# A change to a kernel

A Trainium2 kernel in raw Bass. Each change is traced through the code before it is run; then its result is given, and at the end why.

## The kernel

This version passes the check below. Parts that the changes do not touch are left out, as marked.

~~~python
from contextlib import ExitStack
import concourse.bass as bass
from concourse import mybir
P = 128
ALU = mybir.AluOpType
ACT = mybir.ActivationFunctionType
AX = mybir.AxisListType
F32 = mybir.dt.float32
F32R = mybir.dt.float32r
BF16 = mybir.dt.bfloat16
U32 = mybir.dt.uint32
NEG = -1.0e30
TAKEN = -3.0e38
RING = 2
WSLOTS = 4
# ... lines 16 to 19 left out
    cut = next((e * expert_rows for e in range(1, experts + 1) if lo < e * expert_rows < hi), lo + 64)
    return [(0, cut - lo, min(lo // expert_rows, experts)), (cut - lo, P, min(cut // expert_rows, experts))]
def macaron_kernel(nc, a, out):
    NBATCH, SEQ, C = a["L0_attn_x"].shape
    KT = C // P
# ... lines 25 to 27 left out
    HEADS = C // a["L0_attn_Wk"].shape[1]
    HD = a["L0_attn_Wk"].shape[1]
    SCALE = float(HD) ** -0.5
# ... lines 31 to 42 left out
    DI, NST = a["L1_attn_A_log"].shape
    DXB = 128
    XH = DXB // NST
    REP = DI // DXB
    JT = DI // P
    OZ, OX, OB, OC = 0, DI, 2 * DI, 2 * DI + DXB
    WIN = OC + DI
    TAPS = a["L1_attn_conv_w"].shape[1]
    REC = 2 * KT * P + C
    assert (SEQ, C, KT, NT, HD, NST, JT, REP, H1, TOP0) == (512, 256, 2, 4, 16, 16, 4, 4, 64, 2)
    with ExitStack() as ctx:
# ... lines 54 to 66 left out
        iwh = sb("iwh", [P, RING, SEQ], F32R)
        iwl = sb("iwl", [P, RING, SEQ], F32R)
        bqh = sb("bqh", [2 * NST, JT, SEQ], F32R)
        bql = sb("bql", [2 * NST, JT, SEQ], F32R)
        sel_b = sb("sel_b", [2 * NST, NST, P], F32R)
        sel_c = sb("sel_c", [P, NST, P], F32R)
        w_in = sb("w_in", [P, KT, WIN])
        w_dtin = sb("w_dtin", [P, KT, P])
        w_dt = sb("w_dt", [P, DI])
        w_out = sb("w_out", [P, JT, C])
        wq = sb("wq", [P, KT, C])
        wk = sb("wk", [P, KT, HPT, HD])
        wv = sb("wv", [P, KT, HD])
        wo = sb("wo", [P, KT, C])
# ... lines 81 to 91 left out
        conv_w = sb("conv_w", [P, JT, TAPS])
        conv_b = sb("conv_b", [P, JT])
        dt_b = sb("dt_b", [P, JT])
        d_skip = sb("d_skip", [P, JT])
        a_neg = sb("a_neg", [P, JT, NST])
# ... lines 97 to 110 left out
        XPAD = SEQ + TAPS - 1
        ARENA = RING * XPAD + (NBATCH * KT + 6 * RING + DECAYS + 3) * SEQ
        arena = sb("arena", [P, ARENA])
        wts = [sq[:, c, 1, :] for c in range(RING)]
        def region(at, *dims):
# ... lines 116 to 119 left out
            v = arena[:, at:at + n]
# ... lines 121 to 123 left out
            return v, at + n
        stage, o = region(0, WSLOTS, 3, C)
        st_in, o = region(o, 10, C)
        st_dtin, o = region(o, C)
        st_dt, o = region(o, JT, P)
        st_out, o = region(o, KT, DI)
        st_g0, o = region(o, C)
        st_g1, o = region(o, C)
        outbuf = region(0, 16, C)[0]
# ... lines 133 to 138 left out
        osb, o = region(o, NT, C)
        oT, o = region(o, KT, SEQ)
        est0, o = region(o, RING, 3, C)
        att_end = o
        est1 = sq[:, :, :, :].rearrange("p r k s -> p (r k s)")[:, 0:RING * 3 * C].rearrange("p (u w c) -> p u w c", u=RING, w=3)
# ... lines 144 to 148 left out
        zg, o = region(0, RING, SEQ)
        xpad, o = region(o, RING, XPAD)
        xact, o = region(o, RING, SEQ)
# ... lines 152 to 160 left out
        xns, o = region(o, NBATCH, KT, SEQ)
        assert o == ARENA
        convd = sq[:, :, :, :].rearrange("p r k s -> p (r k s)").rearrange("p (g n) -> p g n", n=P)
        dtx = xpad[:, :, TAPS - 1:XPAD]
        bh_all = xnh[:, :, :, :].rearrange("p r k s -> p (r k) s")
        bl_all = xnl[:, :, :, :].rearrange("p r k s -> p (r k) s")
        dt_in = xn[:, :, :, :].rearrange("p r k s -> p (r k) s")
        ps = ctx.enter_context(nc.psum_tensor("ps", [P, 8, SEQ], F32))
# ... lines 169 to 215 left out
        x_updated = sem("x_updated")
# ... lines 217 to 236 left out
        dt_in_kept = sem("dt_in_kept")
        bq_in = [sem(f"bq_in{j}") for j in range(JT)]
        proj_ready = sem("proj_ready")
        proj_taken = sem("proj_taken")
# ... lines 241 to 250 left out
        c_lo = sem("c_lo")
        b_spread = sem("b_spread")
        c_spread = sem("c_spread")
# ... lines 254 to 258 left out
        y_gated = sem("y_gated")
        y_out = sem("y_out")
        stored = sem("stored")
        past_sp, past_pool, past_pe, past_dve = (sem(f"past_{e}") for e in ("sp", "pool", "pe", "dve"))
# ... lines 263 to 267 left out
        F0A, ATT, F0B, F1A, SSM, F1B = range(6)
        ROUTED = {F0A: 0, F0B: 1, F1A: 2, F1B: 3}
        TILES = {F0A: TILES0, F0B: TILES0, F1A: TILES1, F1B: TILES1}
        FFNS = [F0A, F0B, F1A, F1B]
        PAIRS_OF = NBATCH // 2
        NCONST = 25
        D0 = 18
        D1 = 15
        def tiles_before(layer, pr):
            return sum(PAIRS_OF * TILES[f] for f in FFNS if f < layer) + pr * TILES[layer]
        def slot_uses(layer, s):
            return len([t for t in range(TILES[layer]) if t % WSLOTS == s])
        def slot_count(layer, pr, s):
            return sum(PAIRS_OF * slot_uses(f, s) for f in FFNS if f < layer) + pr * slot_uses(layer, s)
        def ring_uses(layer, s):
            return len([t for t in range(TILES[layer]) if t % RING == s])
        def ring_count(layer, pr, s):
            return sum(PAIRS_OF * ring_uses(f, s) for f in FFNS if f < layer) + pr * ring_uses(layer, s)
        def dve_route_before(layer, chunk):
            n = 0
            for f in FFNS:
                if f < layer:
                    n = n + NBATCH * (D0 if f in (F0A, F0B) else D1)
            return n + chunk * (D0 if layer in (F0A, F0B) else D1)
        def ROUTED_EXP(layer, chunk):
            return ROUTED[layer] * NBATCH + chunk
        def x_before(layer):
# ... lines 295 to 304 stand in the diff
        def weight_pieces(g):
            if g == TILES0:
                return [(0, H1, a["L1_ffn_sh_gate_w"], a["L1_ffn_sh_up_w"], a["L1_ffn_sh_down_w"])]
            found, r, end = [], g * P, min(g * P + P, ROWS0)
            up, down = a["L0_ffn_up_w"], a["L0_ffn_down_w"]
            shared, sdown = a["L0_ffn_shared_gw"], a["L0_ffn_shared_dw"]
            while r < end:
                e = min(r // H0, E0)
                i = r - e * H0
                m = min((H0 if e < E0 else HS) - i, end - r)
                if e < E0:
                    w = up[e, i:i + m, :], up[e, H0 + i:H0 + i + m, :], down[e, :, i:i + m]
                else:
                    w = shared[HS + i:HS + i + m, :], shared[i:i + m, :], sdown[:, i:i + m]
                found.append((r - g * P, r - g * P + m, *w))
                r += m
            return found
        def padding(g):
            return {TILES0 - 1: ROWS0 - P * (TILES0 - 1), NPREP - 1: H1}.get(g, P)
        def stage_count(g):
            return 48 * sum(len(weight_pieces(x)) for x in range(g % WSLOTS, g + 1, WSLOTS))
        @block.sync
        def _(sp):
            xr = a["L0_attn_x"].rearrange("b (t p) c -> p (b t) c", p=P)
            sp.dma_start(xnat[:, :].rearrange("p (t c) -> p t c", c=C), xr[:, 0:8, :]).then_inc(x_loaded, 16)
            sp.dma_start(xnat2[:, :].rearrange("p (t c) -> p t c", c=C), xr[:, 8:16, :]).then_inc(x_loaded, 16)
# ... lines 331 to 357 left out
            sp.sem_inc(route_stored, 16 * RING)
            for s in range(WSLOTS):
                sp.sem_inc(e_stored[s], 16)
            def route_out(layer, c, chunk, routed):
                sp.wait_ge(route_kept, routed + 1)
                sp.sem_inc(past_sp, 1)
# ... lines 364 to 366 left out
            def load_record(layer, t, s, g):
                src = wrec0 if layer in (F0A, F0B) else wrec1
                sp.wait_ge(down_done, 2 * (g - WSLOTS + 1) + RING)
                sp.sem_inc(past_sp, 1)
                sp.dma_start(wslot[:, s, :, :].rearrange("p h w -> p (h w)").bitcast(F32), src[bass.ds(t, 1), :, :].rearrange("t p w -> (t p) w")).then_inc(wrec_in[s], 16)
            def load_routing(pr, r, g, pieces):
                sp.wait_ge(weighted, 2 * (g - RING + 1) + RING)
                sp.sem_inc(past_sp, 1)
# ... lines 375 to 377 left out
            def ffn(layer):
                n = TILES[layer]
                with sp.Fori(0, PAIRS_OF) as pr:
                    base = tiles_before(layer, pr)
                    sp.wait_ge(down_done, 2 * base + RING)
                    sp.sem_inc(past_sp, 1)
# ... lines 384 to 389 left out
                    sp.sem_inc(past_sp, 1)
# ... lines 391 to 409 left out
            def expert_records():
                gu, dp = a["L1_ffn_gu_w"], a["L1_ffn_dp_w"]
                sp.wait_ge(xn_ready, KT * NBATCH * (ATT + 1))
                with sp.Fori(0, PAIRS // WSLOTS) as h:
                    for u in range(WSLOTS):
                        E = WSLOTS * h + u
                        sp.wait_ge(e_turned, E + 1)
                        sp.sem_inc(past_sp, 1)
# ... lines 418 to 424 left out
                    for u in range(WSLOTS):
                        E = WSLOTS * h + u
                        sp.wait_ge(e_lo, E + 2)
                        sp.sem_inc(past_sp, 1)
# ... lines 429 to 432 left out
            def ssm():
                def move_b(b, j):
                    rows = slice(2 * NST * j, 2 * NST * (j + 1))
# ... lines 436 to 438 left out
                for j in range(JT):
                    move_b(0, j)
                sp.wait_ge(b_lo, NBATCH)
                with sp.Fori(0, NBATCH - 1) as b:
                    for j in range(JT):
                        sp.wait_ge(bx_done, STEPS * b + NST * (j + 1) + RING)
                        sp.sem_inc(past_sp, 1)
# ... lines 446 to 457 left out
        def turned_groups():
            groups = []
            for b in range(NBATCH):
                half = (xnat if b < 2 else xnat2).rearrange("p (t c) -> p t c", c=C)
# ... lines 462 to 464 left out
            for r in range(0, 10, 2):
                srcs = [(st_in[:, r + q, k * P:k * P + P], (2 * k + q) * P) for k in range(KT) for q in range(2)]
                whole = lambda v: v[:, 0:SEQ].rearrange("p (k n) -> p k n", k=KT)
                if r < JT:
                    copies = [(w_in[:, :, OZ + r * P:OZ + r * P + 2 * P], whole)]
                elif r == JT:
                    xrep = w_in[:, :, OX:OX + DI].rearrange("p k (h r n) -> p k h r n", h=XH, r=REP)
# ... lines 472 to 474 left out
                    copies.append((w_in[:, :, OB:OB + DXB], lambda v: whole(v)[:, :, P:2 * P]))
                else:
                    copies = [(w_in[:, :, OC + (r - 6) * P:OC + (r - 4) * P], whole)]
                groups.append((srcs, P, copies))
            groups.append(([(st_dtin[:, k * P:k * P + P], k * P) for k in range(KT)], P,
                           [(w_dtin[:, :, :], lambda v: v[:, 0:C].rearrange("p (k n) -> p k n", k=KT))]))
            groups.append(([(st_dt[:, j, :], j * P) for j in range(JT)], P, [(w_dt[:, :], lambda v: v[:, 0:DI])]))
            for h in range(2):
                srcs = [(st_out[:, k, (2 * h + j) * P:(2 * h + j + 1) * P], (2 * j + k) * P)
                        for j in range(2) for k in range(KT)]
                groups.append((srcs, P, [(w_out[:, 2 * h:2 * h + 2, :],
# ... lines 486 to 500 left out
        def _(pool):
            done = [0]
            def link(ins):
                done[0] += 1
                ins.then_inc(consts, 1)
                pool.wait_ge(consts, done[0])
            selt = arena[:, 8192:8192 + NST * P]
            selt_b = arena[:, 8192 + NST * P:8192 + 2 * NST * P]
# ... lines 509 to 511 left out
            link(pool.memset(ones[:], 1.0 / C))
# ... lines 513 to 526 left out
            link(pool.affine_select(out=selt.rearrange("p (n h m) -> p n h m", n=NST, h=HPT),
                                    in_=selt.rearrange("p (n h m) -> p n h m", n=NST, h=HPT),
                                    compare_op=ALU.not_equal, fill=1.0, base=0,
                                    pattern=[[1, NST], [NST, HPT], [0, NST]], channel_multiplier=-1))
            link(pool.tensor_copy(sel_c[:, :, :].rearrange("p n m -> p (n m)"), selt))
            link(pool.memset(selt_b, 0.0))
            link(pool.affine_select(out=selt_b.rearrange("p (n h m) -> p n h m", n=NST, h=2),
                                    in_=selt_b.rearrange("p (n h m) -> p n h m", n=NST, h=2),
                                    compare_op=ALU.not_equal, fill=1.0, base=0,
                                    pattern=[[1, NST], [NST, 2], [0, 64]], channel_multiplier=-1))
            link(pool.tensor_copy(sel_b[:, :, :].rearrange("p n m -> p (n m)"), selt_b[0:2 * NST, :]))
            assert done[0] == NCONST
# ... lines 539 to 546 left out
            pool.sem_inc(weighted, RING)
            pool.sem_inc(y_added, RING)
            pool.sem_inc(y_gated, 1)
# ... lines 550 to 566 left out
            def ssm():
                def times_x(N, r):
                    pool.wait_ge(proj_taken, JOBS * N + 3 + RING)
                    pool.wait_ge(dt_done, N + 1)
                    pool.tensor_tensor(dtx[:, r, :], dt[:, r, :], xact[:, r, :], ALU.mult).then_inc(dtx_done, 1)
                times_x(0, 0)
                with pool.Fori(0, NBATCH) as b:
                    for j in range(JT):
                        J, r = JT * b + j, j % RING
                        pool.wait_ge(skip_set, J + 1)
                        for n in range(NST):
                            s = STEPS * b + NST * j + n
                            pool.wait_ge(hc_done, s + 1 + RING)
                            pool.wait_ge(y_added, s + RING)
                            pool.tensor_tensor(xact[:, r, :], xact[:, r, :], hc[:, n % RING, :], ALU.add).then_inc(y_added, 1)
                            if n == POOL_AT["dtx"]:
                                times_x(J + 1, (j + 1) % RING)
                        pool.wait_ge(y_added, NST * J + NST + RING)
                        pool.tensor_tensor(xact[:, r, :], xact[:, r, :], zg[:, r, :], ALU.mult).then_inc(y_gated, 1)
            def attention():
                pool.wait_ge(xn_ready, KT * NBATCH * (ATT + 1))
                pool.tensor_copy(xn[:, 0, :, :], xns[:, 0, :, :]).then_inc(xn_copied, 1)
                with pool.Fori(0, NBATCH - 1) as b:
                    pool.wait_ge(qkv_ready, 4 * b + 4)
                    pool.sem_inc(past_pool, 1)
                    pool.tensor_copy(xn[:, 0, :, :], xns[:, b + 1, :, :]).then_inc(xn_copied, 1)
# ... lines 593 to 599 left out
        def _(pe):
            pe.wait_ge(consts, NCONST)
            for n, (srcs, rows, _) in enumerate(TURNED):
# ... lines 603 to 608 left out
                for src, at in srcs:
                    last = pe.transpose(ps[:, 4 + n % RING, at:at + rows], src, ident[0:rows, 0:rows])
                last.then_inc(m_turned, 1)
            for g in range(NPREP):
                s, bank = g % WSLOTS, 2 * (g % RING)
# ... lines 614 to 617 left out
                for w in range(2):
                    for k in range(KT):
                        pe.transpose(ps[:, bank, (2 * k + w) * P:(2 * k + w + 1) * P], stage[:, s, w, k * P:k * P + P], ident[:])
                for k in range(KT):
                    last = pe.transpose(ps[:, bank + 1, k * P:k * P + P], stage[:, s, 2, k * P:k * P + P], ident[:])
                last.then_inc(rec_turned, 1)
            pe.sem_inc(down_done, RING)
            pe.sem_inc(e_turned, WSLOTS)
            pe.sem_inc(c_spread, RING)
            pe.sem_inc(route_turned, 1)
            pe.sem_inc(prob_turned, RING)
            pe.sem_inc(pv_done, RING)
            def product(bank, pairs, start=True, stop=True):
                for n, (w, v) in enumerate(pairs):
                    last = pe.matmul(bank, w, v, start=start and n == 0, stop=stop and n == len(pairs) - 1)
                return last
            def normalise(layer, b, c, x_count):
                R = layer * NBATCH + b
                pe.wait_ge(x_updated, x_count + 1)
                product(ps[:, 4 + c, :], [(ones[:], xT[:, k, b, :]) for k in range(KT)]).then_inc(mean_ready, 1)
                return R
            def variance(R, c):
                pe.wait_ge(squared, R + 1)
                product(ps[:, 6 + c, :], [(ones[:], sq[:, c, k, :]) for k in range(KT)]).then_inc(var_ready, 1)
            def normalise_all(layer):
                for b in range(0, NBATCH, 2):
                    if b:
                        pe.wait_ge(centred, KT * (layer * NBATCH + b))
                    Rs = [normalise(layer, b + c, c, x_before(layer)) for c in range(2)]
# ... lines 647 to 650 left out
            def route(layer, R, c, routed):
                gw, E = (gw0, E0) if layer in (F0A, F0B) else (gw1, R1)
                pe.wait_ge(xn_ready, KT * (R + 1))
                for i in range(NT):
                    last = product(ps[:, 2 + c, i * E:i * E + E],
                                   [(xn[:, c, k, i * P:i * P + P], gw[:, k, :]) for k in range(KT)])
                last.then_inc(logits_ready, 1)
            def route_turn(layer, c, routed):
                rows = R0 if layer in (F0A, F0B) else R1
                pe.wait_ge(route_ready, routed + 2)
                for i in range(NT):
                    last = pe.transpose(ps[0:rows, c, i * P:i * P + P], wr[:, i, 0:rows], ident[:])
                last.then_inc(route_turned, 1)
            def gate_up(q, c, s):
                pe.wait_ge(silu_done, q + 1)
                for w, bank, free, ready in ((0, 4 + c, silu_done, gate_ready), (1, 6 + c, prod_done, up_ready)):
                    if w:
                        pe.wait_ge(prod_done, q + 1)
                    pairs = []
                    for k in range(KT):
                        at = slice((2 * k + w) * P, (2 * k + w + 1) * P)
                        pairs += [(wslot[:, s, 0, at], xnh[:, c, k, :]), (wslot[:, s, 0, at], xnl[:, c, k, :]),
                                  (wslot[:, s, 1, at], xnh[:, c, k, :])]
                    product(ps[:, bank, :], pairs).then_inc(ready, 1)
            def down(q, c, s, start=False, stop=False):
                pe.wait_ge(hid_lo, q + 1 + RING)
                for k in range(KT):
                    at = slice(2 * KT * P + k * P, 2 * KT * P + k * P + P)
                    for n, (w, v) in enumerate(((wslot[:, s, 0, at], iwh[:, c, :]), (wslot[:, s, 0, at], iwl[:, c, :]),
                                                (wslot[:, s, 1, at], iwh[:, c, :]))):
                        last = pe.matmul(ps[:, 2 * c + k, :], w, v, start=start and n == 0, stop=stop and n == 2,
                                         skip_group_check=True)
                last.then_inc(down_done, 1)
            def ffn(layer):
                n = TILES[layer]
                with pe.Fori(0, PAIRS_OF) as pr:
                    base = tiles_before(layer, pr)
                    Rs = [normalise(layer, 2 * pr + c, c, x_before(layer)) for c in range(2)]
                    for c in range(2):
                        variance(Rs[c], c)
                    pe.wait_ge(x_updated, x_before(layer) + 2 * KT * pr + 1)
# ... lines 692 to 718 left out
            def attention():
# ... lines 720 to 722 left out
                with pe.Fori(0, NBATCH) as b:
                    pe.wait_ge(xn_copied, b + 1)
                    product(ps[:, 2, :], [(wk[:, k, :, :].rearrange("p m d -> p (m d)"), xn[:, 0, k, :]) for k in range(KT)]).then_inc(qkv_ready, 1)
                    pe.wait_ge(e_lo, EPB * b + 1)
                    for m in range(KT):
                        product(ps[:, m, :], [(wq[:, k, m * P:m * P + P], xn[:, 0, k, :]) for k in range(KT)]).then_inc(qkv_ready, 1)
                    for i in range(NT):
                        last = product(ps[:, 3, i * HD:i * HD + HD],
                                       [(xn[:, 0, k, i * P:i * P + P], wv[:, k, :]) for k in range(KT)])
                    last.then_inc(qkv_ready, 1)
# ... lines 733 to 735 left out
                    def scores(u):
                        U = NU * b + u
                        pe.wait_ge(prob_ready, U + 1)
                        for i, h, at, n in UNITS[u]:
                            pe.matmul(ps[:, 4 + u % RING, at * P:(at + n) * P], qT[:, h // HPT, i * P:i * P + P],
                                      kpad[:, h % HPT, 0:n * P], start=True, stop=False)
                            last = pe.matmul(ps[:, 4 + u % RING, (at + n - 1) * P:(at + n) * P], identb[:], maskb[:],
                                             start=False, stop=True)
                        last.then_inc(score_ready, 1)
                    def turn(u):
# ... lines 746 to 748 left out
                        for m in range(NT):
                            last = pe.transpose(ps[:, 6 + u % RING, m * P:m * P + P], prob[:, u % RING, m * P:m * P + P], ident[:])
                        last.then_inc(prob_turned, 1)
                    def values(u):
                        U = NU * b + u
                        pe.wait_ge(probT_kept, U + 1 + RING)
                        for i, h, at, n in UNITS[u]:
                            col = (i % 2) * C + h * HD
                            last = product(ps[:, 2 + i // 2, col:col + HD],
                                           [(probT[:, u % RING, (at + m) * P:(at + m + 1) * P], vt[:, m, :]) for m in range(n)])
                        last.then_inc(pv_done, 1)
                    def turn_experts(i):
# ... lines 761 to 766 left out
                        for k in range(KT):
                            last = pe.transpose(ps[:, 1, k * P:k * P + P], estage[s][:, 2, k * P:k * P + P], ident[:])
                        last.then_inc(e_turned, 1)
                    for u in range(NU + 3):
                        if u < NU:
                            scores(u)
                        if u < NU and u % PER_PAIR == 1:
                            turn_experts(u // PER_PAIR)
                        if 2 <= u < NU + 2:
                            turn(u - 2)
                        if u >= 3:
                            values(u - 3)
                    pe.wait_ge(o_normed, 2 * (b + 1))
                    for m in range(KT):
                        for i in range(NT):
                            last = pe.transpose(ps[:, 4 + m, i * P:i * P + P], osb[:, i, m * P:m * P + P], ident[:])
                        last.then_inc(o_turned, 1)
                    pe.wait_ge(o_kept, KT * (b + 1))
                    for k in range(KT):
                        last = product(ps[:, 6 + k, :], [(wo[:, m, k * P:k * P + P], oT[:, m, :]) for m in range(KT)])
                    last.then_inc(attn_out, 1)
            def ssm():
                normalise_all(SSM)
                for b in range(NBATCH):
                    if b >= 2:
                        pe.wait_ge(b_lo, b - 1)
                        pe.wait_ge(dt_in_kept, b - 1)
# ... lines 794 to 832 stand in the diff
                            s = STEPS * b + NST * j + n
                            pe.wait_ge(bx_done, s + 1)
# ... lines 835 to 846 stand in the diff
            pe.wait_ge(small_loaded, 160)
            ffn(F0A)
            attention()
            ffn(F0B)
            ffn(F1A)
            ssm()
            ffn(F1B)
            pe.wait_ge(x_updated, x_before(6) + 1)
            for g in range(8):
                if g >= RING:
                    pe.wait_ge(out_kept, g - RING + 1)
                for i in range(2):
                    t = 2 * g + i
                    for k in range(KT):
                        last = pe.transpose(ps[:, g % RING, i * C + k * P:i * C + k * P + P],
                                            xT[:, k, t // NT, (t % NT) * P:(t % NT + 1) * P], ident[:])
                last.then_inc(out_turned, 1)
        @block.scalar
        def _(act):
            with nc.allow_non_contiguous_dma(reason="columns of 512 parameters, once"):
                act.dma_start(bias0[:], a["L0_ffn_gate_bias"].rearrange("(o e) -> o e", o=1).broadcast_to([P, E0])).then_inc(small_loaded, 16)
                act.dma_start(conv_w[:], a["L1_attn_conv_w"].rearrange("(j p) k -> p j k", p=P)).then_inc(small_loaded, 16)
                act.dma_start(conv_b[:], a["L1_attn_conv_b"].rearrange("(j p) -> p j", p=P)).then_inc(small_loaded, 16)
                act.dma_start(dt_b[:], a["L1_attn_dt_proj_b"].rearrange("(j p) -> p j", p=P)).then_inc(small_loaded, 16)
# ... lines 871 to 878 left out
            for g in range(NPREP):
                s, bank = g % WSLOTS, 2 * (g % RING)
# ... lines 881 to 883 left out
                act.activation(wslot[:, s, 0, :], ps[:, bank:bank + 2, :].rearrange("p k s -> p (k s)")[:, 0:REC],
                               ACT.Copy).then_inc(rec_hi, 1)
            act.sem_inc(silu_done, RING)
            act.sem_inc(proj_taken, RING)
            act.sem_inc(prob_ready, RING)
            def spread(layer, b, cs, into=None):
# ... lines 890 to 893 left out
                for c in cs:
                    act.wait_ge(var_ready, R[c] + 1)
                    act.activation(sq[:, c, 0, :], ps[:, 6 + c, :], ACT.Ln, bias=epsc[:, 0:1]).then_inc(log_done, 1)
# ... lines 897 to 900 left out
            def spread_all(layer):
                for b in range(0, NBATCH, 2):
                    if b:
                        act.wait_ge(xn_ready, KT * (layer * NBATCH + b))
                    spread(layer, b, (0, 1), [xns[:, b + c, :, :] for c in range(2)])
            def silu(q, c):
                act.wait_ge(gate_ready, q + 1)
                act.wait_ge(prod_done, q + 1)
                act.activation(gact[:, c, :], ps[:, 4 + c, :], ACT.Silu).then_inc(silu_done, 1)
            def hidden_hi(q, c):
                act.wait_ge(weighted, q + 1 + RING)
                act.wait_ge(down_done, q + 1)
                act.activation(iwh[:, c, :], iw[:, c, :], ACT.Copy).then_inc(hid_hi, 1)
            def ffn(layer):
                n = TILES[layer]
                with act.Fori(0, PAIRS_OF) as pr:
                    base = tiles_before(layer, pr)
                    R = spread(layer, 2 * pr, (0, 1))
                    for c in range(2):
                        act.wait_ge(xn_ready, KT * (R[c] + 1))
                        act.activation(xnh[:, c, :, :], xn[:, c, :, :], ACT.Copy).then_inc(xn_hi, 1)
# ... lines 922 to 932 left out
                    for c in range(2):
# ... lines 934 to 937 left out
                        act.activation(wts[c][0:rows, :], ps[0:rows, c, :], ACT.Copy).then_inc(route_kept, 1)
                    act.activation(tiny[:, 0:1], epsc[:, 0:1], ACT.Silu)
# ... lines 940 to 943 left out
            def attention():
                spread_all(ATT)
                with act.Fori(0, NBATCH) as b:
                    for m in range(KT):
                        act.wait_ge(qkv_ready, 4 * b + m + 2)
                        act.activation(qT[:, m, :], ps[:, m, :], ACT.Copy).then_inc(q_kept, 1)
                    act.wait_ge(qkv_ready, 4 * (b + 1))
                    act.activation(vt[:, :, :], ps[:, 3, 0:NT * HD].rearrange("p (i d) -> p i d", i=NT), ACT.Copy).then_inc(v_kept, 1)
                    act.wait_ge(inv_ready, b + 1)
                    for u in range(NU):
                        U, r = NU * b + u, u % RING
                        act.wait_ge(negmax, U + 1)
                        act.wait_ge(prob_turned, U + 1)
                        for p, (i, h, at, n) in enumerate(UNITS[u]):
                            last = act.activation(prob[:, r, at * P:(at + n) * P], ps[:, 4 + r, at * P:(at + n) * P], ACT.Exp,
                                                  bias=nb[:, r, p:p + 1], scale=SCALE, accum_out=psums[:, i, h:h + 1])
                        last.then_inc(prob_ready, 1)
                        if u % PER_PAIR == 2:
                            i = u // PER_PAIR
                            act.wait_ge(e_turned, EPB * b + i + 1 + WSLOTS)
                            act.wait_ge(e_stored[i % WSLOTS], 16 * (EPB // WSLOTS * b + i // WSLOTS) + 16)
                            act.activation(wslot[:, i % WSLOTS, 0, :], ps[:, 0:2, :].rearrange("p k s -> p (k s)")[:, 0:REC],
                                           ACT.Copy).then_inc(e_hi, 1)
                    for m in range(KT):
                        act.wait_ge(o_turned, KT * b + m + 1)
                        act.activation(oT[:, m, :], ps[:, 4 + m, :], ACT.Copy).then_inc(o_kept, 1)
            def ssm():
                spread_all(SSM)
                for b in range(NBATCH):
                    act.wait_ge(b_ready, b + 1)
                    act.activation(bh_all[:, b, :], ps[:, (2 * b) % 4, :], ACT.Copy).then_inc(b_hi, 1)
                    act.wait_ge(dt_in_ready, b + 1)
# ... lines 976 to 1001 stand in the diff
                    act.wait_ge(dt_abs, N + 1)
                    act.activation(sp_e, sp_e, ACT.Exp, scale=-1.0).then_inc(dt_exp, 1)
                def log_one(N):
                    act.wait_ge(dt_one, N + 1)
                    act.activation(sp_l, sp_1, ACT.Ln).then_inc(dt_log, 1)
                for m in range(JOBS):
                    take(0, m, 0, 0, False)
                exp_abs(0, 0, False)
                log_one(0)
                act.activation(tiny[:, 1:2], epsc[:, 0:1], ACT.Exp)
                with act.Fori(0, NBATCH) as b:
                    for j in range(JT):
                        J, r = JT * b + j, j % RING
                        N, rn, jn = J + 1, (j + 1) % RING, (j + 1) % JT
                        act.wait_ge(dt_done, J + 1)
                        for n in range(NST):
                            s = STEPS * b + NST * j + n
                            act.wait_ge(scanned, s + 1)
                            act.activation(da[:, n % DECAYS, :], dt[:, r, :], ACT.Exp, scale=a_neg[:, j, n:n + 1]).then_inc(decay_ready, 1)
# ... lines 1021 to 1038 stand in the diff
            ffn(F1A)
            ssm()
            ffn(F1B)
        @block.vector
        def _(dve):
            dve.sem_inc(rec_lo, RING)
            dve.sem_inc(e_lo, 1)
            dve.sem_inc(x_updated, 1)
            dve.sem_inc(prod_done, RING)
            dve.sem_inc(hid_lo, RING)
            dve.sem_inc(probT_kept, RING)
            dve.sem_inc(inv_ready, 1)
            dve.sem_inc(route_ready, 1)
            dve.sem_inc(bx_done, RING)
            dve.sem_inc(hc_done, RING)
            dve.sem_inc(scanned, DECAYS)
            dve.wait_ge(small_loaded, 160)
            for k in range(KT):
                dve.tensor_copy(wk[:, k, 1:HPT, :], wk[:, k, 0:1, :].broadcast_to([P, HPT - 1, HD])).then_inc(small_ready, 1)
            dve.wait_ge(a_ready, 1)
            dve.tensor_scalar(a_neg[:], a_neg[:], -1.0, None, ALU.mult).then_inc(small_ready, 1)
            for n, (_, rows, copies) in enumerate(TURNED):
                dve.wait_ge(m_turned, n + 1)
                for dst, view in copies:
                    last = dve.tensor_copy(dst, view(ps[:, 4 + n % RING, :]))
                last.then_inc(m_kept, 1)
            for g in range(NPREP):
                s, bank = g % WSLOTS, 2 * (g % RING)
                dve.wait_ge(rec_hi, g + 1)
                dve.tensor_tensor(wslot[:, s, 1, :], ps[:, bank:bank + 2, :].rearrange("p k s -> p (k s)")[:, 0:REC],
# ... lines 1069 to 1081 left out
            def normalise_all(layer):
                for b in range(0, NBATCH, 2):
                    normalise(layer, b, (0, 1), [xns[:, b + c, :, :] for c in range(2)])
            def route(layer, chunk, c):
                routed = ROUTED[layer] * NBATCH + chunk
                start = dve_route_before(layer, chunk)
                done = [0]
                def link(ins):
                    done[0] += 1
                    ins.then_inc(route_dve, 1)
                    return ins
                def after():
                    dve.wait_ge(route_dve, start + done[0])
                dve.wait_ge(logits_ready, routed + 1)
                if layer in (F0A, F0B):
                    E = E0
                    dve.wait_ge(route_exp, ROUTED_EXP(layer, chunk) + 1)
                    link(dve.tensor_scalar(ex[:, :, 0:E], ex[:, :, 0:E], 1.0, None, ALU.add))
# ... lines 1100 to 1102 left out
                    link(dve.tensor_tensor(mk[:, :, 0:E], lg[:, :, 0:E], bias0[:, :].unsqueeze(1).broadcast_to([P, NT, E]), ALU.add))
                    after()
                    dve.sem_inc(past_dve, 1)
# ... lines 1106 to 1108 left out
                    dve.sem_inc(past_dve, 1)
# ... lines 1110 to 1118 left out
                    link(dve.tensor_tensor(ex[:, :, 0:E], ex[:, :, 0:E], mk[:, :, 0:E], ALU.add))
# ... lines 1120 to 1122 left out
                else:
                    E = E1
                    link(dve.tensor_copy(lg[:, :, :], ps[:, 2 + c, 0:NT * R1].rearrange("p (i e) -> p i e", i=NT)))
                    after()
                    dve.sem_inc(past_dve, 1)
# ... lines 1128 to 1130 left out
                    dve.sem_inc(past_dve, 1)
# ... lines 1132 to 1139 left out
                    link(dve.tensor_scalar(ex[:, :, E:R1], ex[:, :, E:R1], 1.0, None, ALU.add))
                    after()
                link(dve.tensor_reduce(rsum[:, :], ex[:, :, 0:E], AX.X, ALU.add))
# ... lines 1143 to 1152 left out
                assert done[0] == (D0 if layer in (F0A, F0B) else D1), done
# ... lines 1154 to 1158 left out
            def hidden_lo(q, c):
                dve.wait_ge(hid_hi, q + 1)
                dve.wait_ge(down_done, q + 1)
                dve.tensor_tensor(iwl[:, c, :], iw[:, c, :], iwh[:, c, :], ALU.subtract).then_inc(hid_lo, 1)
            def ffn(layer):
                n = TILES[layer]
                with dve.Fori(0, PAIRS_OF) as pr:
# ... lines 1166 to 1177 left out
                    for c in range(2):
                        for k in range(KT):
                            x = xT[:, k, 2 * pr + c, :]
                            dve.scalar_tensor_tensor(x, ps[:, 2 * c + k, :], 0.5, x, ALU.mult, ALU.add).then_inc(x_updated, 1)
            def attention():
                normalise_all(ATT)
                with dve.Fori(0, NBATCH) as b:
# ... lines 1185 to 1187 left out
                    for u in range(NU + 2):
                        U, r = NU * b + u, u % RING
                        if u < NU:
                            dve.wait_ge(score_ready, U + 1)
                            S = ps[:, 4 + r, :]
                            if len(UNITS[u]) == 1:
                                last = dve.tensor_reduce(mx[:, r, 0:1], S, AX.X, ALU.max)
                                np_ = 1
                            elif UNITS[u][1][3] == 2:
                                last = dve.tensor_reduce(mx[:, r, :], S.rearrange("p (h k) -> p h k", h=2), AX.X, ALU.max)
                                np_ = 2
                            else:
                                dve.tensor_reduce(mx[:, r, 0:1], S[:, 0:3 * P], AX.X, ALU.max)
                                last = dve.tensor_reduce(mx[:, r, 1:2], S[:, 3 * P:SEQ], AX.X, ALU.max)
                                np_ = 2
                            last.then_inc(max_found, 1)
# ... lines 1204 to 1215 left out
                                              wslot[:, i % WSLOTS, 0, :], ALU.subtract).then_inc(e_lo, 1)
                    dve.wait_ge(prob_ready, NU * (b + 1) + RING)
                    dve.reciprocal(pinv[:, :, :], psums[:, :, :]).then_inc(inv_ready, 1)
                    dve.wait_ge(pv_done, NU * (b + 1) + RING)
                    dve.wait_ge(inv_ready, b + 2)
                    for m in range(2):
                        dve.tensor_tensor(osb[:, 2 * m:2 * m + 2, :].rearrange("p i (h d) -> p (i h) d", d=HD),
                                          ps[:, 2 + m, :].rearrange("p (g d) -> p g d", d=HD),
                                          pinv[:, 2 * m:2 * m + 2, :].rearrange("p i h -> p (i h)").unsqueeze(2).broadcast_to([P, 2 * HEADS, HD]),
                                          ALU.mult).then_inc(o_normed, 1)
                    dve.wait_ge(attn_out, b + 1)
                    for k in range(KT):
                        x = xT[:, k, b, :]
                        dve.tensor_tensor(x, ps[:, 6 + k, :], x, ALU.add).then_inc(x_updated, 1)
            def ssm():
                dve.memset(xpad[:, :, 0:TAPS - 1], 0.0)
                dve.memset(xact[:, (JT - 1) % RING, :], 0.0)
                normalise_all(SSM)
                for b in range(NBATCH):
                    dve.wait_ge(b_hi, b + 1)
                    dve.tensor_tensor(bl_all[:, b, :], ps[:, (2 * b) % 4, :], bh_all[:, b, :], ALU.subtract).then_inc(b_lo, 1)
                dve.wait_ge(xn_ready, KT * NBATCH * (SSM + 1))
                for j in range(JT):
# ... lines 1239 to 1245 stand in the diff
                    dve.tensor_scalar(sp_1, sp_e, 1.0, None, ALU.add).then_inc(dt_one, 1)
                    dve.wait_ge(dt_one, N + 1)
                    dve.scalar_tensor_tensor(sp_e, sp_1, -1.0, sp_e, ALU.add, ALU.subtract).then_inc(dt_lost, 1)
                def softplus_sum(N, r):
                    dve.wait_ge(dt_log, N + 1)
                    dve.scalar_tensor_tensor(dt[:, r, :], dt[:, r, :], 0.0, sp_l, ALU.max, ALU.add).then_inc(dt_sum, 1)
                def softplus_done(N, r):
                    dve.wait_ge(dt_sum, N + 1)
                    dve.wait_ge(dt_lost, N + 1)
                    dve.tensor_tensor(dt[:, r, :], dt[:, r, :], sp_e, ALU.subtract).then_inc(dt_done, 1)
                def add_out(J, b):
                    for k in range(KT):
                        x = xT[:, k, b, :]
                        dve.wait_ge(y_out, KT * J + k + 1)
                        dve.wait_ge(x_updated, x_before(SSM) + KT * J + 1)
                        dve.tensor_tensor(x, ps[:, 6 + k, :], x, ALU.add).then_inc(x_updated, 1)
                split_c(0, 0)
                one_plus(0)
                softplus_sum(0, 0)
                softplus_done(0, 0)
                with dve.Fori(0, NBATCH) as b:
                    for j in range(JT):
                        J, r = JT * b + j, j % RING
                        N, rn, jn = J + 1, (j + 1) % RING, (j + 1) % JT
                        def read_out(n):
                            s = STEPS * b + NST * j + n
                            dve.wait_ge(scanned, s + 1 + DECAYS)
                            dve.wait_ge(c_spread, s + 1 + RING)
                            dve.wait_ge(y_added, s + 1)
                            dve.tensor_tensor(hc[:, n % RING, :], hst[:, n % RING, :], ps[:, 2 + n % RING, :], ALU.mult).then_inc(hc_done, 1)
                        dve.wait_ge(dtx_done, J + 1)
                        for n in range(NST):
                            s, q = STEPS * b + NST * j + n, n % RING
                            dve.wait_ge(b_spread, s + 1)
                            dve.wait_ge(scanned, s - 1 + DECAYS)
                            dve.tensor_tensor(bx[:, q, :], dtx[:, r, :], ps[:, q, :], ALU.mult).then_inc(bx_done, 1)
# ... lines 1282 to 1286 left out
                            dve.tensor_tensor_scan(hst[:, q, :], da[:, n % DECAYS, :], bx[:, q, :], 0.0, ALU.mult, ALU.add).then_inc(scanned, 1)
                            if n == DVE_AT["add"]:
                                add_out(J, b if j else (b + NBATCH - 1) % NBATCH)
                            if n == DVE_AT["C"]:
                                split_c(N, rn)
                            if n == DVE_AT["one"]:
                                one_plus(N)
                            if n == DVE_AT["sum"]:
                                softplus_sum(N, rn)
                            if n == DVE_AT["done"]:
                                softplus_done(N, rn)
                        read_out(NST - 1)
                add_out(NBATCH * JT, NBATCH - 1)
# ... lines 1300 to 1322 left out
~~~

## The check

Each version is built for the chip and then run in the instruction-level simulator with its race detector on. The run must end, and the outputs must be finite and agree with the reference within bounds. A version can fail by a data race, a semaphore race, a deadlock, NaN or inf, wrong values, a read of memory that it has not written, or a refusal by the build. The simulator fills memory that was never written with NaN and refuses most reads of bytes that still belong to an earlier tile.

## Change 1, to the kernel above

~~~diff
--- before.py
+++ after.py
@@ -295,10 +295,12 @@
             return KT * NBATCH * layer + (KT * (NBATCH * (JT - 1) + 1) if layer > SSM else 0)
         JOBS = 5
         PROJ_BANK = (4, 5, 4, 5, 4)
-        PE_AT = {"x": 1, "put": 2, "C": 3, "conv": 6, "z": 8, "dt": 9}
-        ACT_AT = {"x": 4, "C": 5, "conv": 9, "dt": 11, "log": 15, "skip": 2}
-        POOL_AT = {"dtx": 14}
-        DVE_AT = {"add": 3, "C": 6, "one": 11, "sum": 13, "done": 14}
+        PARTS = (1, KT, TAPS, KT, KT)
+        JOB_NAMES = ("dt", "x", "conv", "C", "z")
+        PE_AT = {"dt": 0, "x": 1, "put": 3, "conv": 5, "C": 9, "z": 11}
+        ACT_AT = {"skip": 2, "dt": 3, "x": 5, "log": 7, "conv": 12, "C": 12, "z": 14}
+        POOL_AT = {"dtx": 13}
+        DVE_AT = {"add": 5, "one": 6, "sum": 8, "done": 9, "C": 12}
         STEPS = JT * NST
         NPREP = TILES0 + 1
         EPB = PAIRS // NBATCH
@@ -794,39 +796,44 @@
                     pe.wait_ge(xn_ready, KT * (SSM * NBATCH + b + 1))
                     product(ps[:, (2 * b) % 4, :], [(w_in[:, k, OB:OB + P], xns[:, b, k, :]) for k in range(KT)]).then_inc(b_ready, 1)
                     product(ps[:, (2 * b + 1) % 4, :], [(w_dtin[:, k, :], xns[:, b, k, :]) for k in range(KT)]).then_inc(dt_in_ready, 1)
-                def project(N, m, b, j):
-                    pe.wait_ge(proj_taken, JOBS * N + max(m, 1) + 1)
-                    if m == 3:
-                        pe.wait_ge(c_lo, N + 1)
-                    if m == 4:
-                        pe.wait_ge(dt_in_kept, NBATCH)
-                    pe.sem_inc(past_pe, 1)
-                    if m == 2:
-                        pairs = [(convd[:, TAPS * j + k, :], xpad[:, j % RING, k:k + SEQ]) for k in range(TAPS)]
-                    elif m == 4:
-                        pairs = [(w_dt[:, j * P:(j + 1) * P], dt_in[:, b, :])]
+                def project(N, m, b, j, part):
+                    if part == 0:
+                        pe.wait_ge(proj_taken, JOBS * N + max(m, 1) + 1)
+                        if m == 0:
+                            pe.wait_ge(dt_in_kept, NBATCH)
+                        if m == 1:
+                            pe.wait_ge(c_lo, N + 1)
+                        if m == 2:
+                            pe.wait_ge(proj_taken, JOBS * N + 2 + RING)
+                        pe.sem_inc(past_pe, 1)
+                    if m == 0:
+                        w, v = w_dt[:, j * P:(j + 1) * P], dt_in[:, b, :]
+                    elif m == 2:
+                        w, v = convd[:, TAPS * j + part, :], xpad[:, j % RING, part:part + SEQ]
                     else:
-                        at = {0: OX, 1: OC, 3: OZ}[m] + j * P
-                        pairs = [(w_in[:, k, at:at + P], xns[:, b, k, :]) for k in range(KT)]
-                    product(ps[:, PROJ_BANK[m], :], pairs).then_inc(proj_ready, 1)
-                def put_out(J, j):
-                    pe.wait_ge(y_gated, J + 1)
-                    pe.wait_ge(x_updated, x_before(SSM) + KT * J + 1)
-                    for k in range(KT):
-                        pe.matmul(ps[:, 6 + k, :], w_out[:, (j - 1) % JT, k * P:k * P + P], xact[:, (j - 1) % RING, :]).then_inc(y_out, 1)
+                        at = {1: OX, 3: OC, 4: OZ}[m] + j * P
+                        w, v = w_in[:, part, at:at + P], xns[:, b, part, :]
+                    last = pe.matmul(ps[:, PROJ_BANK[m], :], w, v, start=part == 0, stop=part == PARTS[m] - 1,
+                                     skip_group_check=True)
+                    if part == PARTS[m] - 1:
+                        last.then_inc(proj_ready, 1)
+                def put_out(J, j, k):
+                    if k == 0:
+                        pe.wait_ge(y_gated, J + 1)
+                        pe.wait_ge(x_updated, x_before(SSM) + KT * J + 1)
+                    pe.matmul(ps[:, 6 + k, :], w_out[:, (j - 1) % JT, k * P:k * P + P], xact[:, (j - 1) % RING, :]).then_inc(y_out, 1)
                 pe.wait_ge(diagonals, JT * TAPS)
                 pe.wait_ge(centred, KT * NBATCH * (SSM + 1))
                 pe.wait_ge(log_done, NBATCH * (SSM + 1))
                 for m in range(JOBS):
-                    project(0, m, 0, 0)
+                    for part in range(PARTS[m]):
+                        project(0, m, 0, 0, part)
                 pe.wait_ge(b_lo, NBATCH)
                 with pe.Fori(0, NBATCH) as b:
                     after = (b + 1) % NBATCH
                     for j in range(JT):
                         J = JT * b + j
                         ahead = (J + 1, b, j + 1) if j < JT - 1 else (J + 1, after, 0)
-                        def job(m):
-                            project(ahead[0], m, ahead[1], ahead[2])
                         pe.wait_ge(bq_in[j], 32 * b + 32)
                         pe.wait_ge(c_lo, J + 1)
                         for n in range(NST):
@@ -835,12 +842,13 @@
                             product(ps[:, n % RING, :], [(sel_b[:, n, :], bqh[:, j, :]), (sel_b[:, n, :], bql[:, j, :])]).then_inc(b_spread, 1)
                             pe.wait_ge(hc_done, s + 1)
                             product(ps[:, 2 + n % RING, :], [(sel_c[:, n, :], iwh[:, j % RING, :]), (sel_c[:, n, :], iwl[:, j % RING, :])]).then_inc(c_spread, 1)
-                            for m, name in enumerate(("x", "C", "conv", "z", "dt")):
-                                if n == PE_AT[name]:
-                                    job(m)
-                            if n == PE_AT["put"]:
-                                put_out(J, j)
-                put_out(NBATCH * JT, 0)
+                            for m, name in enumerate(JOB_NAMES):
+                                if 0 <= n - PE_AT[name] < PARTS[m]:
+                                    project(ahead[0], m, ahead[1], ahead[2], n - PE_AT[name])
+                            if 0 <= n - PE_AT["put"] < KT:
+                                put_out(J, j, n - PE_AT["put"])
+                for k in range(KT):
+                    put_out(NBATCH * JT, 0, k)
             pe.wait_ge(small_ready, 3)
             pe.wait_ge(m_kept, len(TURNED))
             pe.wait_ge(rec_lo, NPREP + RING)
@@ -976,26 +984,27 @@
                     act.activation(dt_in[:, b, :], ps[:, (2 * b + 1) % 4, :], ACT.Copy).then_inc(dt_in_kept, 1)
                 def take(N, m, r, j, ring):
                     act.wait_ge(proj_ready, JOBS * N + m + 1)
+                    bank = ps[:, PROJ_BANK[m], :]
                     if m == 0:
+                        act.activation(dt[:, r, :], bank, ACT.Identity, bias=dt_b[:, j:j + 1]).then_inc(proj_taken, 1)
+                    elif m == 1:
                         if ring:
                             act.wait_ge(bx_done, NST * (N - 1) + RING)
-                        act.activation(xpad[:, r, TAPS - 1:XPAD], ps[:, 4, :], ACT.Copy).then_inc(proj_taken, 1)
-                    elif m == 1:
-                        if ring:
-                            act.wait_ge(c_spread, NST * (N - 1) + RING)
-                        act.activation(iwh[:, r, :], ps[:, 5, :], ACT.Copy).then_inc(proj_taken, 1)
+                        act.activation(xpad[:, r, TAPS - 1:XPAD], bank, ACT.Copy).then_inc(proj_taken, 1)
                     elif m == 2:
                         if ring:
                             act.wait_ge(y_out, KT * N)
-                        act.activation(xact[:, r, :], ps[:, 4, :], ACT.Silu, bias=conv_b[:, j:j + 1]).then_inc(proj_taken, 1)
+                        act.activation(xact[:, r, :], bank, ACT.Silu, bias=conv_b[:, j:j + 1]).then_inc(proj_taken, 1)
                     elif m == 3:
                         if ring:
+                            act.wait_ge(c_spread, NST * (N - 1) + RING)
+                        act.activation(iwh[:, r, :], bank, ACT.Copy).then_inc(proj_taken, 1)
+                    else:
+                        if ring:
                             act.wait_ge(y_gated, N)
-                        act.activation(zg[:, r, :], ps[:, 5, :], ACT.Silu).then_inc(proj_taken, 1)
-                    else:
-                        act.activation(dt[:, r, :], ps[:, 4, :], ACT.Identity, bias=dt_b[:, j:j + 1]).then_inc(proj_taken, 1)
+                        act.activation(zg[:, r, :], bank, ACT.Silu).then_inc(proj_taken, 1)
                 def exp_abs(N, r, ring):
-                    act.wait_ge(proj_taken, JOBS * N + JOBS + RING)
+                    act.wait_ge(proj_taken, JOBS * N + 1 + RING)
                     if ring:
                         act.wait_ge(dt_done, N)
                     act.activation(sp_e, dt[:, r, :], ACT.Abs).then_inc(dt_abs, 1)
@@ -1021,18 +1030,19 @@
                             if n == ACT_AT["skip"]:
                                 act.wait_ge(dtx_done, J + 1)
                                 act.activation(xact[:, r, :], xact[:, r, :], ACT.Copy, scale=d_skip[:, j:j + 1]).then_inc(skip_set, 1)
+                            if n == ACT_AT["dt"]:
+                                take(N, 0, rn, jn, True)
+                                exp_abs(N, rn, True)
                             if n == ACT_AT["x"]:
-                                take(N, 0, rn, jn, True)
-                            if n == ACT_AT["C"]:
                                 take(N, 1, rn, jn, True)
+                            if n == ACT_AT["log"]:
+                                log_one(N)
                             if n == ACT_AT["conv"]:
                                 take(N, 2, rn, jn, True)
+                            if n == ACT_AT["C"]:
                                 take(N, 3, rn, jn, True)
-                            if n == ACT_AT["dt"]:
+                            if n == ACT_AT["z"]:
                                 take(N, 4, rn, jn, True)
-                                exp_abs(N, rn, True)
-                            if n == ACT_AT["log"]:
-                                log_one(N)
             ffn(F0A)
             attention()
             ffn(F0B)
@@ -1239,7 +1249,7 @@
                     for k in range(TAPS):
                         dve.tensor_scalar(convd[:, TAPS * j + k, :], ident[:], conv_w[:, j, k:k + 1], None, ALU.mult).then_inc(diagonals, 1)
                 def split_c(N, r):
-                    dve.wait_ge(proj_taken, JOBS * N + 2 + RING)
+                    dve.wait_ge(proj_taken, JOBS * N + 4 + RING)
                     dve.tensor_tensor(iwl[:, r, :], ps[:, 5, :], iwh[:, r, :], ALU.subtract).then_inc(c_lo, 1)
                 def one_plus(N):
                     dve.wait_ge(dt_exp, N + 1)
~~~

### Trace

1. Hunks, in order.
   - Constants: jobs renumbered dt=0, x=1, conv=2, C=3, z=4. `PROJ_BANK` stays (4, 5, 4, 5, 4). `PARTS`, `JOB_NAMES` and new `*_AT` positions are added.
   - PE `project`: gains `part`; touches banks 4 and 5 and the waits on `proj_taken`, `c_lo`, `dt_in_kept`; increments `proj_ready` at the last part. `put_out` is split per k (banks 6, 7; `y_gated`, `x_updated`, `y_out`). The prologue loops over parts.
   - PE step loop: issues one part per step; the closing `put_out` runs per k.
   - ACT `take`: branches re-keyed to the new numbers (`dt`, `xpad`, `xact`, `iwh`, `zg`). `exp_abs` waits on `JOBS * N + 1 + RING`.
   - ACT step loop: positions of the takes move.
   - DVE `split_c`: waits on `JOBS * N + 4 + RING`.

2. Constants against code. `PARTS = (1, KT, TAPS, KT, KT)` is 1, 2, TAPS, 2, 2. Positions on PE: dt at 0, x at 1-2, put at 3-4, conv from 5, C at 9-10, z at 11-12. TAPS is `conv_w`'s shape and is not printed as a number; if it is 4, conv takes 5-8 and the job order on PE stays dt, x, conv, C, z. ACT at n = 12 tests conv before C, so its order agrees. `proj_ready` is incremented once per job, so `take`'s `JOBS * N + m + 1` counts jobs in that order.

3. Operands of the split matmuls. Part 0 has `start=True`, the final part `stop=True`. Within one bank the accumulation of one job is interleaved only with banks 0-3 and not with the other projection bank's open group, because the parts of two jobs do not overlap. The Trainium skill's PSUM page says `first_mm` clears bits in one bank × quadrants only, so a partial sum in bank 4 or 5 survives the spreading products between its parts. The operands are the same views as before. This closes.

4. PE reuse of bank 4. `act.sem_inc(proj_taken, RING)` starts `proj_taken` at 2. dt of N waits for 5N + 2, so all 5N earlier jobs are taken, z of N-1 included. conv waits for 5N + 3 and then, by `proj_taken, JOBS * N + 2 + RING`, for 5N + 4, so dt and x are taken; that also orders its read of `xpad` after ACT's write. z waits for 5N + 5, so three jobs of N are taken, conv included. For N = 0 the values are 2, 4 and 5. Bank 4 closes.

5. PE reuse of bank 5. Order of use: x(N), C(N), then x(N+1). C waits for 5N + 4, so x(N) is taken. Bank 5 holding C(N) is read by ACT into `iwh` and by DVE in `split_c`: `ps[:, 5, :], iwh[:, r, :], ALU.subtract).then_inc(c_lo, 1)`. The next overwrite is x(N+1), so x(N) must follow `split_c(N-1)`. The code says
   `if m == 1: pe.wait_ge(c_lo, N + 1)`.
   Question: does `c_lo` reach N + 1 before x(N)? The wait names `split_c(N)` rather than `split_c(N-1)`, if `c_lo` starts at 0.

6. Starting value of `c_lo`. The printed seed lists of PE, ACT and DVE do not contain it. Some Pool lines are left out, so the question is tested from the passing code. There, PE waits `c_lo, J + 1` before reading `iwl[:, j % RING]` at J = 0, and z(0) (old m = 3) waits `c_lo, 1` before overwriting bank 5, which `split_c(0)` reads. With a seed of 1 both waits would pass with nothing else ordering them: for J = 0, `bx_done, s + 1` and `hc_done, s + 1` are met by their own seeds of 2, and old z's `proj_taken` wait speaks only of ACT. The passing version would then race. So `c_lo` starts at 0, and its value is the number of finished `split_c` calls; `.then_inc(c_lo, 1)` is its only printed increment.

7. First trip by hand, prologue of `ssm`, N = 0.
   - PE `project(0, 0, 0, 0, 0)`: `proj_taken` 2 >= 2; `dt_in_kept` reaches NBATCH from ACT's loop over b. The matmul raises `proj_ready` to 1.
   - ACT `take(0, 0, 0, 0, False)`: `proj_ready` 1 >= 1, writes `dt`, `proj_taken` becomes 3. Next, `take(0, 1, ...)` waits `proj_ready` >= 2.
   - PE `project(0, 1, 0, 0, 0)`: `proj_taken` 3 >= 2 passes; then `c_lo` >= 1, value 0. PE stops there.
   - DVE: after the diagonals, `split_c(0, 0)` waits `proj_taken` >= 0 + 4 + 2 = 6, value 3. DVE stops.
   - Pool: `times_x(0, 0)` waits `proj_taken` >= 5 and stops.
   `proj_taken` reaches 6 only after ACT takes jobs 0 to 3, which needs `proj_ready` = 4, which needs PE past x. PE past x needs `c_lo` = 1, which needs `proj_taken` = 6. The circle is PE to DVE to ACT to PE, and no printed instruction outside it breaks it.

8. Middle and last trips, for completeness. Were the prologue passed, job J = 5 issues x of N = 6 at n = 1 with `c_lo` >= 7, while `split_c(6)` sits at n = 12 on DVE behind C(6), which PE issues at n = 9. The same circle would form at every J, the last included.

9. Remaining places. `exp_abs` waits 5N + 3: one job (dt) taken, which fits. `times_x` waits 5N + 5: dt, x and conv taken, so `xpad` is free for the product, and `dt_done` covers `dt`. `take` m = 3 still holds `c_spread` for `iwh`, m = 2 holds `y_out, KT * N`, m = 4 holds `y_gated, N`. `put_out` at n = 3, 4 precedes DVE's `add` at n = 5 and waits only on the previous job's add. DVE's `split_c` at n = 12 needs ACT's C at n = 12, which follows conv's take; ACT waits there only on older scans. These close on the printed waits.

10. Could another failure come earlier? The layers F0A, attention, F0B and F1A precede `ssm` and none of their lines change. In the prologue, dt's first write to bank 4 follows `diagonals`, `centred` and `log_done`, as the first projection did before, plus `dt_in_kept`. No printed line shows an unordered access before the stop. The circle does not depend on timing. The forecast is a deadlock in the prologue of `ssm`, with PE at `c_lo` >= 1, DVE at `proj_taken` >= 6 and ACT at `proj_ready` >= 2.

Verdict before the run: it deadlocks (chance of passing: 3 in 100).

### Result

The version deadlocked.

~~~text
DeadlockException: Deadlock detected!
simulate(): machine quiescent with 21 timeline(s) still parked — deadlock:
  core 0 I-1172: parked on SemWait { wait: SyncWait { sync_type: semaphore, id: 205, ant_name: Some("bx_done"), wait_mode: sem_ge_reg, wait_value: None, wait_reg: Some("SP_tmp_1169") }, receive_overhead_ns: 0 }
  core 0 I-1879: parked on SemWait { wait: SyncWait { sync_type: semaphore, id: 190, ant_name: Some("proj_taken"), wait_mode: sem_ge_imm, wait_value: Some(5), wait_reg: None }, receive_overhead_ns: 8 }
  core 0 I-5060: parked on SemWait { wait: SyncWait { sync_type: semaphore, id: 201, ant_name: Some("c_lo"), wait_mode: sem_ge_imm, wait_value: Some(1), wait_reg: None }, receive_overhead_ns: 12 }
  core 0 I-7239: parked on SemWait { wait: SyncWait { sync_type: semaphore, id: 189, ant_name: Some("proj_ready"), wait_mode: sem_ge_imm, wait_value: Some(2), wait_reg: None }, receive_overhead_ns: 8 }
[cut]
~~~

## Trying a fix

Steps 5 and 7 of the trace already found this fault: in the prologue, PE is parked on `c_lo` at 1, ACT on `proj_ready` at 2 and Pool on `proj_taken` at 5. DVE's line is cut. The loop's own `pe.wait_ge(c_lo, J + 1)` already protects bank 5.

~~~diff
--- before.py
+++ after.py
@@ -802,6 +802,4 @@
                         if m == 0:
                             pe.wait_ge(dt_in_kept, NBATCH)
-                        if m == 1:
-                            pe.wait_ge(c_lo, N + 1)
                         if m == 2:
                             pe.wait_ge(proj_taken, JOBS * N + 2 + RING)
~~~

The prologue no longer needs `split_c(0)` before x(0). In the loop, x(J + 1) still follows `c_lo` at J + 1, so DVE has finished with bank 5. The other counts fit the new job order: z at n = 11 needs ACT's conv take at n = 12, which needs no later PE step. The remaining risk is a conflict in left-out lines or in the split groups that the first stop hid. Chance of passing: 88 in 100.

The patched version passed the check.

The pass confirms that removing the wait at x ends the circle and that no second fault follows in this check; the patched version was not run on a chip. The patch cures the fault. The loop's wait on `c_lo` at `J + 1` keeps DVE's read of bank 5 ahead of x(J + 1), so it gives up no order needed, no overlap and nothing else of the change.

## Why change 1 failed

The deciding rule comes from the code: a wait must not need an increment that can only follow it. In the kernel before, the same wait stood at z, job 3, after C, job 1, whose take was all that `split_c` needed, so there was no circle.

A chip would hang too, since its engines would wait on the same semaphores (not run).

The trace in hindsight. Step 7 decided it and holds. Step 9 has two slips. "waits only on the previous job's add": `put_out` also waits on `y_gated, J + 1`. "ACT waits there only on older scans": at n = 12 it also waits on `proj_ready`, `y_out` and `c_spread`. Neither touches the verdict, and the patched version passed. Step 6 inferred the unprinted zero start of `c_lo`; the park at 1 confirms that it had not reached 1. Step 2 assumed TAPS = 4, which stays unprinted.

To carry over. When jobs of a pipeline are renumbered, walk the prologue with each wait at its new place, and check that the increment it needs does not depend on a job issued later on the same queue. Here the bank's reuse was already ordered by a wait at the top of the loop.
